# A change to a kernel

A Trainium2 kernel in raw Bass. Each change is traced through the code before it is run; then its result is given, and at the end why.

## The inputs

From the reference program:

~~~python
kernel_name = 'mk_macaron_d1_jaxref_r8_591c04'
~~~

The reference program's inputs, by name, type and shape:

~~~text
L0_attn_x: float32 [4, 512, 128]
L0_attn_Wa: float32 [128, 16]
L0_attn_ba: float32 [16]
L0_attn_We: float32 [128, 16]
L0_attn_be: float32 [16]
L0_attn_Wi: float32 [128, 128]
L0_attn_Wo: float32 [128, 128]
L0_attn_Wv: float32 [128, 128]
L0_attn_Wout: float32 [128, 128]
L0_attn_chi: float32 [16]
L0_attn_beta_p: float32 [16]
L0_attn_iv_p: float32 [16]
L0_attn_ov_p: float32 [16]
L0_ffn_gate_w: float32 [128, 8]
L0_ffn_Wg: float32 [8, 128, 256]
L0_ffn_Wu: float32 [8, 128, 256]
L0_ffn_Wd: float32 [8, 256, 128]
~~~

## The kernel

This version passes the check below. Parts that the changes do not touch are left out, as marked.

~~~python
import math
from contextlib import ExitStack
import concourse.bass as bass
from concourse import mybir
P = 128
F32 = mybir.dt.float32
F32R = mybir.dt.float32r
F16 = mybir.dt.float16
BF16 = mybir.dt.bfloat16
U32 = mybir.dt.uint32
I32 = mybir.dt.int32
ALU = mybir.AluOpType
ACT = mybir.ActivationFunctionType
AX = mybir.AxisListType
LOWEST = -3.0e38
LN_EPS = 1e-5
SUM_EPS = 1e-8
class Steps:
    def __init__(self, eng, sem, turn=0, per=0):
        self.eng, self.sem, self.before, self.n, self.per = eng, sem, turn * per, 0, per
    def did(self, ins):
        self.n += 1
        ins.then_inc(self.sem, 1)
    def settle(self):
        self.eng.wait_ge(self.sem, self.before + self.n)
    def end_turn(self):
        assert self.n == self.per, (self.n, self.per)
def macaron_block(nc, x_in, Wa, ba, We, be, Wi, Wo, Wv, Wout, chi, beta_p, iv_p, ov_p, gate_w, Wg, Wu, Wd, out):
    B, S, D = x_in.shape
    H = Wa.shape[1]
    DH = D // H
    E, _, I = Wg.shape
    K = max(1, int(S / E * 2))
    C = S // P
    CL = C // 2
    T = B * C
    BE = B * E
    MI = I // P
    G = 4
    HG = H // G
    PARTS = 4
    ROWS = PARTS * DH
    TILE = P // 2
    MAX_ROW = TILE - 1
    PAIRS = HG // 2
    VW = 32
    SCORE_SCALE = 1.0 / math.sqrt(DH)
    assert D == P and K == P and S == 512 and DH == 8 and H == 16 and MI == 2 and E == 8 and BE == 32
    with ExitStack() as ctx:
        def sb(name, shape, dt=F32):
            return ctx.enter_context(nc.sbuf_tensor(name, shape, dt))
        def sem(name):
            return ctx.enter_context(nc.semaphore(name))
        ident = sb("ident", [P, P])
        zeros = sb("zeros", [P, S], F16)
        token_row = sb("token_row", [P, S])
        ones_row = sb("ones_row", [1, 64])
        slot_row = sb("slot_row", [P, K], F16)
        earlier = sb("earlier", [P, P], F16)
        ones = sb("ones", [P, P], F16)
# ... lines 61 to 98 left out
        slot = sb("slot", [P, C, BE], F16)
# ... lines 100 to 115 left out
        q_stack, k_stack = stacks[:, 0], stacks[:, 1]
# ... lines 117 to 120 left out
        max_rows = sb("max_rows", [HG * C, 2, P], F32R)
        probs = sb("probs", [P, C, HG, S])
        pick = probs[:].rearrange("p k c s -> p (k c s)").bitcast(F16).rearrange("p (b c e s) -> p b c e s", b=B, c=C, e=E)
        heads_out = sb("heads_out", [P, 2, S])
        work = heads_out[0:2 * BE, :, 0:S // 2]
        den_a = sb("den_a", [P, C, HG])
        den_b = sb("den_b", [P, C, HG])
        den_r = sb("den_r", [P, C, HG])
        HEAD_COLS = DH + 2
        turned = sb("turned", [P, C, HG, HEAD_COLS])
        combined = sb("combined", [P, T, D])
        combinedT = xnT
        picked_hi, picked_lo = picked[:, 0], picked[:, 1]
# ... lines 134 to 141 left out
        parts_dram = nc.dram_tensor("parts_dram", [2, B, H, DH, PARTS, S], F32, kind="Internal").ap()
        k_rows_dram = nc.dram_tensor("k_rows_dram", [TILE - ROWS, G * PAIRS * S], F32, kind="Internal").ap()
        ps = ctx.enter_context(nc.psum_tensor("ps", [P, 8, 512], F32))
# ... lines 145 to 148 left out
        attention_consts = sem("attention_consts")
# ... lines 150 to 154 left out
        def by(n, name):
            return [sem(f"{name}{i}") for i in range(n)]
# ... lines 157 to 186 left out
        max_scores_ready = sem("max_scores_ready")
        max_taken = sem("max_taken")
        max_turned, max_rows_ready = sem("max_turned"), sem("max_rows_ready")
        scores_ready = sem("scores_ready")
        probs_ready = sem("probs_ready")
        probs_used = sem("probs_used")
        values_ready = sem("values_ready")
        heads_copied = sem("heads_copied")
        heads_turned = sem("heads_turned")
        heads_taken = sem("heads_taken")
        dens_summed, dens_ready, dens_inverted = sem("dens_summed"), sem("dens_ready"), sem("dens_inverted")
        dve_heads = sem("dve_heads")
        heads_normed = sem("heads_normed")
        combined_turned, combinedT_ready = sem("combined_turned"), sem("combinedT_ready")
        attention_out, x_attended = sem("attention_out"), sem("x_attended")
        MAX_RING = 4
        SCORE_BANKS = (4, 5, 7)
        RING = len(SCORE_BANKS)
# ... lines 205 to 208 left out
        MAX_UNITS = HG * C
        EXP_UNITS = C * HG
        STACK_DMAS = 2 * 2 * 16
        MAX_SLOT, HEADS_SLOT = 2, 11
        SLOTS = EXP_UNITS + 2
        def score_slot(u):
            return u + (u >= MAX_SLOT) + (u >= HEADS_SLOT - 1)
        def score_bank(slot):
            return SCORE_BANKS[slot % RING]
        def max_bank(u):
            return u % MAX_RING
        def exps_before(slot):
            back = slot - RING
            if back < 0:
                back += SLOTS
                return back - 2 - EXP_UNITS + 1
            return back - (back > MAX_SLOT) - (back > HEADS_SLOT) + 1
        def max_unit(u):
            return u // HG, (u + 1) % HG
        TURN_BANK, OUT_BANK = (0, 0, 0, 4), (1, 1, 1, 5)
        HEADS_AT, TURN_AT = 3, 4
        INVERT_AT = 13
        def after(i, o, per, more=0):
            return i * (2 * per) + (per * o + more)
        def pick_bank(n):
            return 2 + 2 * (n % 3)
        block = ctx.enter_context(nc.Block())
        @block.sync
        def _(sp):
# ... lines 238 to 240 left out
            def load_expert(l, e, u):
                sp.dma_start(w_gu[:, u:u + 1, 0, :], Wg.rearrange("e d i -> d e i")[:, bass.ds(e, 1), :]).then_inc(expert_loaded[l][u], 16)
                sp.dma_start(w_gu[:, u:u + 1, 1, :], Wu.rearrange("e d i -> d e i")[:, bass.ds(e, 1), :]).then_inc(expert_loaded[l][u], 16)
                sp.dma_start(wd_sb[:, u:u + 1], Wd.rearrange("e (m p) d -> p e m d", p=P)[:, bass.ds(e, 1)]).then_inc(expert_loaded[l][u], 16)
# ... lines 245 to 261 left out
            def load_experts(l):
                with sp.Fori(1, E // 2) as i:
                    for u in range(2):
                        sp.wait_ge(down_done[l], 2 * i + (u - 1))
                        load_expert(l, 2 * i + u, u)
            load_experts(0)
            def store_parts(b):
                for half, (parts, ready) in enumerate(((part_hi, qk_hi_ready), (part_lo, qk_lo_ready))):
                    for qk in range(2):
                        blocks = parts_dram[qk, b].rearrange("h d (m n) t -> m n (h d) t", m=2)
                        sp.wait_ge(ready, 2 * b + qk + 1)
                        twice = blocks[half] if qk == 0 else blocks[:, half]
                        sp.dma_start(twice.rearrange("n r t -> r n t"),
                                     parts[:, b % 2, qk, :].bitcast(F32).unsqueeze(1).broadcast_to([P, 2, S])).then_inc(parts_stored[b % 2][qk], 16)
            def load_stacks(b, g):
                for qk, stack in enumerate((q_stack, k_stack)):
                    rows = parts_dram[qk].rearrange("b (g pp jj) d a t -> g jj b (d a) pp t", g=G, pp=PAIRS)
                    for jj in range(2):
                        sp.dma_start(stack[TILE * jj:TILE * jj + ROWS, g].bitcast(F32),
                                     rows[g, jj, bass.ds(b, 1)].squeeze(0)).then_inc(stacks_loaded[g], 16)
            def load_max_rows(n, g):
                sp.wait_ge(max_rows_ready, n + 1)
                for jj in range(2):
                    row = q_stack[TILE * jj + MAX_ROW:TILE * jj + TILE, g]
                    sp.dma_start(row.bitcast(F32).rearrange("r pp (c t) -> r (pp c) t", c=C),
                                 max_rows[2 * C * jj:2 * C * (jj + 1), g % 2, :].bitcast(F32)).then_inc(max_rows_loaded[g], 16)
            sp.wait_ge(k_rows_stored, 32)
            sp.wait_ge(gate_up_done[0], 2 * MI * E)
# ... lines 290 to 306 left out
            with sp.Fori(0, B - 1) as b:
                for step in range(1, G + 1):
                    n = b * G + step
                    sp.wait_ge(scores_ready, n * EXP_UNITS + 1)
                    load_stacks(b + 1, (step + 3) % G)
                    load_max_rows(n + 1, (step + 1) % G)
# ... lines 313 to 323 left out
        def _(pool):
            for counter, start in head_starts:
                pool.sem_inc(counter, start)
            nc.gpsimd.memset(norm_eps[:], LN_EPS).then_inc(eps_made, 1)
            nc.gpsimd.memset(ident[:], 0.0).then_inc(pool_consts, 1)
            nc.gpsimd.memset(ones[:], 1.0).then_inc(pool_consts, 1)
            nc.gpsimd.memset(ones_row[:], 1.0).then_inc(ones_row_made, 1)
            pool.wait_ge(pool_consts, 1)
            nc.gpsimd.affine_select(out=ident[:], in_=ident[:], compare_op=ALU.not_equal, fill=1.0, base=0,
                                    pattern=[[-1, P]], channel_multiplier=1).then_inc(ident_made, 1)
            pool.wait_ge(pool_consts, 2)
            nc.gpsimd.affine_select(out=earlier[:], in_=ones[:], compare_op=ALU.is_gt, fill=0.0, base=0,
                                    pattern=[[1, P]], channel_multiplier=-1).then_inc(consts_made, 1)
            nc.gpsimd.iota(slot_row[:], pattern=[[1, K]], base=1, channel_multiplier=0,
                           allow_small_or_imprecise_dtypes=True).then_inc(consts_made, 1)
            nc.gpsimd.iota(token_row[:], pattern=[[1, S]], base=0, channel_multiplier=0,
                           allow_small_or_imprecise_dtypes=True).then_inc(consts_made, 1)
            nc.gpsimd.iota(row_i[:, 0:1], pattern=[[0, 1]], base=0, channel_multiplier=1).then_inc(consts_made, 1)
            nc.gpsimd.memset(zeros[:], 0.0).then_inc(consts_made, 1)
            nc.gpsimd.iota(facts[:, :, :, :, 0], pattern=[[0, C], [0, BE]], base=0, channel_multiplier=1,
                           allow_small_or_imprecise_dtypes=True).then_inc(consts_made, 1)
            nc.gpsimd.iota(facts[:, :, :, :, 1], pattern=[[P, C], [0, BE]], base=0, channel_multiplier=0,
                           allow_small_or_imprecise_dtypes=True).then_inc(consts_made, 1)
            def attention_constants():
                nc.gpsimd.memset(bias_row[:, 0:D], 0.0).then_inc(pool_consts, 1)
                nc.gpsimd.memset(v_ext[:], 0.0).then_inc(pool_consts, 1)
                pool.wait_ge(pool_consts, 4)
                nc.gpsimd.memset(v_ext[:, :, :, :, DH + 1:DH + 2], 1.0).then_inc(attention_consts, 1)
            def halves(l):
                for b in range(B):
                    t = slice(b * C, (b + 1) * C)
                    pool.wait_ge(xn_ready[2 * l], C * (b + 1))
                    nc.gpsimd.tensor_copy(xn_hi[:, t], xn[:, t]).then_inc(pool_halves[l], 1)
                    pool.wait_ge(pool_halves[l], b + 1)
                    nc.gpsimd.tensor_tensor(xn_lo[:, t], xn[:, t], xn_hi[:, t], ALU.subtract).then_inc(halves_ready[l], 1)
            def affinity_parts(l):
                parts = facts[:].rearrange("p (h cl) b e w -> p cl h (b e) w", cl=CL)
                aff = affinity[:].rearrange("p cl h b e -> p cl h (b e)")
                rest = residue[:].rearrange("p n cl h b e -> p n cl h (b e)")
                pool.wait_ge(affinity_ready[l], 1)
                sources = (aff, rest[:, 0], rest[:, 1])
                done = 0
                for n in range(3):
                    for cl in range(CL):
                        last = nc.gpsimd.tensor_copy(parts[:, cl, :, :, 2 + n], sources[n][:, cl])
                        last.then_inc(pool_facts[l] if n < 2 else facts_ready[l], 1)
                    if n < 2:
                        done += CL
                        pool.wait_ge(pool_facts[l], done)
                        for cl in range(CL):
                            nc.gpsimd.tensor_tensor(rest[:, n, cl], sources[n][:, cl], parts[:, cl, :, :, 2 + n], ALU.subtract).then_inc(pool_facts[l], 1)
                        done += CL
                        pool.wait_ge(pool_facts[l], done)
            def split_weights(l):
                def split(i, o):
                    u = o % 2
                    pool.wait_ge(w_hi_ready[l], after(i, o, 1, 1))
                    nc.gpsimd.tensor_tensor(w_lo[:, u].rearrange("p k i -> p (k i)"), w_gu[:, u].rearrange("p k i -> p (k i)"),
                                            w_hi[:, u].rearrange("p k i -> p (k i)").bitcast(F32), ALU.subtract).then_inc(w_lo_ready[l], 1)
                split(0, 0)
                split(0, 1)
                with pool.Fori(0, E // 2 - 1) as i:
                    for o in (2, 3):
                        split(i, o)
            halves(0)
            affinity_parts(0)
            split_weights(0)
            attention_constants()
            pool.wait_ge(attention_consts, 1)
            pool.wait_ge(gates_ready, 2)
            def extend_values(b, g):
                heads = slice(g * HG, (g + 1) * HG)
                ex = expression[:, bass.ds(b * C, C), heads].unsqueeze(3)
                v = vae[:, bass.ds(b * C, C), g * HG * DH:(g + 1) * HG * DH].rearrange("p c (j d) -> p c j d", d=DH)
                nc.gpsimd.tensor_tensor(v_ext[:, g, :, :, 0:DH], v, ex.broadcast_to([P, C, HG, DH]), ALU.mult).then_inc(values_ready, 1)
                nc.gpsimd.tensor_copy(v_ext[:, g, :, :, DH:DH + 1], ex).then_inc(values_ready, 1)
            def sum_dens(b, g):
                n = b * G + g
                pool.wait_ge(heads_taken, n + 1)
                zw = z_weight[:, bass.ds(b * C, C), g * HG:(g + 1) * HG]
                nc.gpsimd.tensor_tensor(den_a[:], turned[:, :, :, DH + 1], zw, ALU.mult).then_inc(dens_summed, 1)
                pool.wait_ge(dens_summed, n + 1)
                nc.gpsimd.tensor_tensor(den_b[:], turned[:, :, :, DH], den_a[:], ALU.add).then_inc(dens_ready, 1)
            def norm_heads(b, g):
                pool.wait_ge(dens_inverted, b * G + (g + 1))
                dst = combined[:, bass.ds(b * C, C), g * HG * DH:(g + 1) * HG * DH].rearrange("p c (j d) -> p c j d", j=HG)
                nc.gpsimd.tensor_tensor(dst, turned[:, :, :, 0:DH], den_r[:].unsqueeze(3).broadcast_to([P, C, HG, DH]),
                                        ALU.mult).then_inc(heads_normed, 1)
            for g in range(G):
                extend_values(0, g)
            with pool.Fori(0, B - 1) as b:
                for g in range(G):
                    sum_dens(b, g)
                    pool.wait_ge(probs_used, b * (C * G) + (C * g + 2 * C))
                    extend_values(b + 1, g)
                    norm_heads(b, g)
# ... lines 420 to 426 left out
        def _(act):
            def root(n, b):
                t = slice(b * C, (b + 1) * C)
                act.wait_ge(var_ready[n], C * (b + 1))
                nc.scalar.activation(std[:, t], mean_var[:, t, 1], ACT.Sqrt, bias=norm_eps[:]).then_inc(std_ready[n], 1)
            def copy_xnT(n, b):
                act.wait_ge(xn_turned[n], b + 1)
                nc.scalar.copy(xnT[:, b, :], ps[:, b, :]).then_inc(xnT_ready[n], 1)
            def rotation():
                act.wait_ge(attn_weights_loaded, 16 * 12)
                nc.scalar.activation(hp[:, 0:3], head_params[:, 0:3], ACT.Exp, scale=-1.0).then_inc(act_rot, 1)
                nc.scalar.activation(hp[:, 3:4], head_params[:, 3:4], ACT.Tanh).then_inc(act_rot, 1)
                act.wait_ge(rot_ready, 1)
                nc.scalar.activation(hp[:, 10:12], hp[:, 8:10], ACT.Sin).then_inc(act_rot, 1)
            def round_weights(l, i, o):
                u = o % 2
                act.wait_ge(expert_loaded[l][u], 48 * i + 48 * (o // 2) + 48)
                if o > 1:
                    act.wait_ge(gate_up_done[l], after(i, o, 2 * MI, -2 * MI))
                nc.scalar.copy(w_hi[:, u].rearrange("p k i -> p (k i)"), w_gu[:, u].rearrange("p k i -> p (k i)")).then_inc(w_hi_ready[l], 1)
            def route(l):
                act.wait_ge(shifted_ready[l], 1)
# ... lines 449 to 459 left out
            def experts(l):
                def silus(i, o):
                    for m in range(MI):
                        act.wait_ge(gate_up_done[l], after(i, o, 2 * MI, 2 * m + 1))
                        act.wait_ge(hidden_ready[l], after(i, o, MI, m + 1))
                        nc.scalar.activation(silu[:, m, :], ps[:, 4 + 2 * m, :], ACT.Silu).then_inc(silu_ready[l], 1)
                def copy_down(i, o):
                    act.wait_ge(down_done[l], after(i, o, 1, 1))
                    nc.scalar.copy(down_out[:], ps[:, 6, :]).then_inc(down_copied[l], 1)
                silus(0, 0)
                with act.Fori(0, E // 2 - 1) as i:
# ... lines 471 to 488 left out
            def copy_qk_hi(b):
                for qk in range(2):
                    act.wait_ge(qk_projected, 2 * b + qk + 1)
                    if b >= 2:
                        act.wait_ge(parts_stored[b % 2][qk], 32 * (b // 2))
                    nc.scalar.copy(part_hi[:, b % 2, qk, :], ps[:, 4 + qk, :]).then_inc(qk_hi_ready, 1)
            def copy_max_rows(n, slot):
                act.wait_ge(max_turned, n + 1)
                nc.scalar.copy(max_rows[:, slot, :], ps[0:HG * C, score_bank(MAX_SLOT), 0:P]).then_inc(max_rows_ready, 1)
            root(1, 0)
            copy_xnT(1, 0)
            root(1, 1)
# ... lines 501 to 511 left out
            nc.scalar.activation(gate_exp, vae[:, :, D:], ACT.Exp, scale=-1.0).then_inc(gate_exp_ready, 1)
            def copy_heads(n, slot):
                act.wait_ge(probs_used, n * C + 2 * C)
                act.wait_ge(heads_turned, n + 1)
                nc.scalar.copy(heads_out[:, slot, :], ps[:, 6, :]).then_inc(heads_copied, 1)
            def take_heads(n):
                act.wait_ge(heads_turned, n + 3)
                act.wait_ge(heads_normed, n + 1)
                heads = ps[:, score_bank(HEADS_SLOT), :].rearrange("p (c j w) -> p c j w", c=C, j=HG)
                nc.scalar.copy(turned[:], heads[:, :, :, 0:HEAD_COLS]).then_inc(heads_taken, 1)
            def attend(b, step, has_before, has_next):
                n, g = b * G + step, step % G
                for u in range(EXP_UNITS):
                    act.wait_ge(scores_ready, n * EXP_UNITS + (u + 2))
                    if u % HG == 0:
                        act.wait_ge(probs_used, n * C + (u // HG + 1))
                    nc.scalar.activation(probs[:, u // HG, u % HG, :], ps[:, score_bank(score_slot(u)), :],
                                         ACT.Exp, scale=SCORE_SCALE).then_inc(probs_ready, 1)
                    if u == MAX_SLOT - 1 and has_next:
                        copy_max_rows(n + 1, (g + 1) % 2)
                    if u == HEADS_SLOT - 2 and has_before:
                        take_heads(n - 1)
                    if u == HEADS_AT and has_before:
                        copy_heads(n - 1, (g - 1) % 2)
            attend(0, 0, False, True)
# ... lines 537 to 552 left out
        def _(dve):
            def norm_stats(n, b, steps):
                tiles = range(b * C, (b + 1) * C)
                for t in tiles:
                    steps.did(nc.vector.bn_stats(out=stats[:, t, :], in_=x[:, t, :]))
                steps.settle()
                for t in tiles:
                    nc.vector.bn_aggr(out=mean_var[:, t, :], in_=stats[:, t, :]).then_inc(var_ready[n], 1)
            def norm_apply(n, b, steps):
                t0 = slice(b * C, (b + 1) * C)
                dve.wait_ge(std_ready[n], b + 1)
                steps.did(nc.vector.reciprocal(rstd[:, t0], std[:, t0]))
                steps.settle()
                for t in range(b * C, (b + 1) * C):
                    nc.vector.tensor_scalar(xn[:, t, :], x[:, t, :], mean_var[:, t, 0:1], rstd[:, t:t + 1],
                                            ALU.subtract, ALU.mult).then_inc(xn_ready[n], 1)
            def rotation_angles(steps):
# ... lines 570 to 573 left out
                for s in range(2):
                    nc.vector.tensor_copy(swapped[:, :, s], straight[:, :, 1 - s]).then_inc(swap_ready, 1)
                steps.did(nc.vector.tensor_scalar(row_i[:, 1:2], row_i[:, 0:1], 4, None, ALU.bitwise_and))
                dve.wait_ge(act_rot, 2)
# ... lines 578 to 586 left out
                steps.settle()
                nc.vector.tensor_scalar(hp[:, 9:10], hp[:, 7:8], math.pi / 2, None, ALU.add).then_inc(rot_ready, 1)
            def rotation_rows(steps):
                steps.did(nc.vector.tensor_tensor(hp[:, 12:13], hp[:, 5:6], hp[:, 6:7], ALU.mult))
# ... lines 591 to 671 left out
                def make_place(i, o):
                    u = o % 2
                    dve.wait_ge(scatter_done[l], after(i, o, 1, 1))
                    for b in range(B):
                        nc.vector.tensor_scalar(place[:, u, b, :], token_row[:], indexT[:, b, bass.ds(2 * i + o, 1)], None,
                                                ALU.is_equal).then_inc(place_ready[l], 1)
                def gate_times_up(i, o):
                    u = o % 2
                    for m in range(MI):
                        dve.wait_ge(silu_ready[l], after(i, o, MI, m + 1))
                        dve.wait_ge(gate_up_done[l], after(i, o, 2 * MI, 2 * m + 2))
                        nc.vector.tensor_tensor(hidden[:, u, m, :], silu[:, m, :], ps[:, 5 - m, :], ALU.mult).then_inc(hidden_ready[l], 1)
                def weigh(i, o, before=True):
                    u = o % 2
                    dve.wait_ge(down_turned[l], after(i, o, 1, 1))
                    if before:
                        dve.wait_ge(scatter_ready[l], after(i, o, 2))
                    nc.vector.tensor_tensor(weighted[:], ps[:, 7, :].rearrange("p (b d) -> p b d", b=B),
                                            gateT[:, :, bass.ds(2 * i + o, 1)].broadcast_to([P, B, D]), ALU.mult).then_inc(weighted_ready[l], 1)
                    dve.wait_ge(weighted_ready[l], after(i, o, 1, 2))
                    dve.wait_ge(scatter_done[l], after(i, o, 1, 1))
                    nc.vector.tensor_copy(wy_hi[:, u], weighted[:]).then_inc(scatter_ready[l], 1)
                    dve.wait_ge(scatter_ready[l], after(i, o, 2, 1))
                    nc.vector.tensor_tensor(wy_lo[:, u], weighted[:], wy_hi[:, u].bitcast(F32), ALU.subtract).then_inc(scatter_ready[l], 1)
# ... lines 696 to 707 left out
            def add_moe(l, b):
                dve.wait_ge(moe_turned[l], b + 1)
                xs = x[:, b * C:(b + 1) * C, :].rearrange("p c d -> p (c d)")
                nc.vector.tensor_tensor(xs, xs, ps[:, 4 + b, :], ALU.add).then_inc(x_added[l], 1)
            def take_max(n, step, u):
                g = step % G
                qt, j = max_unit(u)
                dve.wait_ge(max_scores_ready, n * MAX_UNITS + (u + 1))
                col = 2 * (j % 2) + j // 2
                nc.vector.tensor_reduce(neg_max[:, g, col, qt:qt + 1], ps[:, max_bank(u), :], AX.X, ALU.max, negate=True).then_inc(max_taken, 1)
            def take_maxima(n, units):
                for u in units:
                    take_max(n, n, u)
# ... lines 721 to 729 left out
            def split_qk_lo(b):
                for qk in range(2):
                    dve.wait_ge(qk_hi_ready, 2 * b + qk + 1)
                    if b >= 2:
                        dve.wait_ge(parts_stored[b % 2][qk], 32 * (b // 2))
                    nc.vector.tensor_tensor(part_lo[:, b % 2, qk, :], ps[:, 4 + qk, :], part_hi[:, b % 2, qk, :].bitcast(F32),
                                            ALU.subtract).then_inc(qk_lo_ready, 1)
            def add_bias(b):
                for w in range(2):
                    n = 2 * b + w
                    dve.wait_ge(vae_projected, n + 1)
                    nc.vector.tensor_tensor(vae[:, 2 * n:2 * n + 2, :], ps[:, 6 + w, 0:2 * (D + 2 * H)].rearrange("p (t f) -> p t f", t=2),
                                            bias_row[:].unsqueeze(1).broadcast_to([P, 2, D + 2 * H]), ALU.add).then_inc(vae_ready, 1)
# ... lines 743 to 750 left out
                if b == B - 2:
                    split_qk_lo(0)
            norm_apply(1, B - 1, steps)
            dve.wait_ge(attention_consts, 1)
            add_bias(0)
            split_qk_lo(1)
            add_bias(1)
# ... lines 758 to 764 left out
            dve.wait_ge(gate_exp_ready, 1)
            nc.vector.tensor_scalar(gate_one, gate_exp, 1.0, None, ALU.add).then_inc(gate_one_ready, 1)
            dve.wait_ge(gate_one_ready, 1)
            nc.vector.reciprocal(expression[:], gate_one[:, :, H:]).then_inc(gates_ready, 1)
            nc.vector.tensor_scalar(z_weight[:], gate_one[:, :, 0:H], SUM_EPS, None, ALU.mult).then_inc(gates_ready, 1)
            dve.wait_ge(gates_ready, 2)
            def invert_dens(n):
                dve.wait_ge(dens_ready, n + 1)
                nc.vector.reciprocal(den_r[:], den_b[:]).then_inc(dens_inverted, 1)
            def norm_heads(b, g, steps):
                n = b * G + g
                dve.wait_ge(heads_turned, n + 3)
                o = ps[:, score_bank(HEADS_SLOT), :].rearrange("p (c j w) -> p c j w", c=C, j=HG)
                zw = z_weight[:, bass.ds(b * C, C), g * HG:(g + 1) * HG]
                steps.did(nc.vector.tensor_tensor(den_a[:], o[:, :, :, DH + 1], zw, ALU.mult))
                steps.settle()
                steps.did(nc.vector.tensor_tensor(den_b[:], o[:, :, :, DH], den_a[:], ALU.add))
                steps.settle()
                steps.did(nc.vector.reciprocal(den_r[:], den_b[:]))
                steps.settle()
                dst = combined[:, bass.ds(b * C, C), g * HG * DH:(g + 1) * HG * DH].rearrange("p c (j d) -> p c j d", j=HG)
                nc.vector.tensor_tensor(dst, o[:, :, :, 0:DH], den_r[:].unsqueeze(3).broadcast_to([P, C, HG, DH]),
                                        ALU.mult).then_inc(heads_normed, 1)
            def attend(b, step):
                n = b * G + step
                for u in range(MAX_UNITS):
                    take_max(n + 2, step + 2, u)
                    if u == INVERT_AT and step > 0:
                        invert_dens(n - 1)
# ... lines 794 to 797 left out
            def copy_combined(b):
                dve.wait_ge(combined_turned, b + 1)
                nc.vector.tensor_copy(combinedT[:, b, :], ps[:, TURN_BANK[b], :]).then_inc(combinedT_ready, 1)
            def add_attention(b):
                dve.wait_ge(attention_out, b + 1)
                xs = x[:, b * C:(b + 1) * C, :].rearrange("p c d -> p (c d)")
                nc.vector.tensor_tensor(xs, xs, ps[:, OUT_BANK[b], :], ALU.add).then_inc(x_attended, 1)
                dve.wait_ge(x_attended, b + 1)
                norm_stats(2, b, norm_steps)
# ... lines 807 to 830 left out
        def _(pe):
            def chunk(c):
                return slice(c * P, (c + 1) * P)
            def turn_xn(n, b):
                for c in range(C):
                    pe.wait_ge(xn_ready[n], C * b + c + 1)
                    last = nc.tensor.transpose(ps[:, b, chunk(c)], xn[:, C * b + c, :], ident[:])
                last.then_inc(xn_turned[n], 1)
            def logits(l, b):
                pe.wait_ge(xnT_ready[2 * l], b + 1)
                for c in range(C):
                    col = ((c % CL * 2 + c // CL) * B + b) * E
                    last = nc.tensor.matmul(ps[:, 4, col:col + E], xnT[:, b, chunk(c)], gate_sb[:], start=True, stop=True)
                last.then_inc(logits_ready[l], 1)
# ... lines 845 to 891 left out
                    def product(bank, k, cols):
                        nc.tensor.matmul(ps[:, bank, :], w_hi[:, u, k, cols], tokens_hi, start=True, stop=False)
                        nc.tensor.matmul(ps[:, bank, :], w_hi[:, u, k, cols], tokens_lo, start=False, stop=False)
                        nc.tensor.matmul(ps[:, bank, :], w_lo[:, u, k, cols], tokens_hi, start=False, stop=True).then_inc(gate_up_done[l], 1)
# ... lines 896 to 903 left out
                def down(i, o):
                    u = o % 2
                    pe.wait_ge(hidden_ready[l], after(i, o, MI, 2 * MI))
                    for m in range(MI):
                        last = nc.tensor.matmul(ps[:, 6, :], wd_sb[:, u, m, :], hidden[:, u, m, :], start=(m == 0), stop=(m == MI - 1))
                    last.then_inc(down_done[l], 1)
                def turn_down(i, o):
                    pe.wait_ge(down_copied[l], after(i, o, 1, 1))
                    pe.wait_ge(weighted_ready[l], after(i, o, 1, 1))
                    for b in range(B):
                        last = nc.tensor.transpose(ps[:, 7, chunk(b)], down_out[:, chunk(b)], ident[:])
                    last.then_inc(down_turned[l], 1)
                def scatter(i, o, final):
                    u = o % 2
                    pe.wait_ge(place_ready[l], after(i, o, B, B))
                    pe.wait_ge(scatter_ready[l], after(i, o, 2, 2))
                    for b in range(B):
                        nc.tensor.matmul(ps[:, b, :], wy_hi[:, u, b, :], place[:, u, b, :], start=False, stop=False, skip_group_check=True)
                        last = nc.tensor.matmul(ps[:, b, :], wy_lo[:, u, b, :], place[:, u, b, :], start=False, stop=final, skip_group_check=True)
                        if final:
                            last.then_inc(scattered[l], 1)
                    if not final:
                        last.then_inc(scatter_done[l], 1)
# ... lines 927 to 958 left out
            def project_qk(b):
                pe.wait_ge(xnT_ready[1], b + 1)
                if b == 0:
                    pe.wait_ge(x_added[0], 2)
                for qk, w in enumerate((wi_sb, wo_sb)):
                    if b > 0:
                        pe.wait_ge(qk_lo_ready, 2 * (b - 1) + qk + 1)
                    nc.tensor.matmul(ps[:, 4 + qk, :], w[:], xnT[:, b, :], start=True, stop=True).then_inc(qk_projected, 1)
            def project_vae(b):
                pe.wait_ge(xnT_ready[1], b + 1)
                if b == 0:
                    pe.wait_ge(x_added[0], B)
                for w in range(2):
                    if b > 0:
                        pe.wait_ge(vae_ready, 2 * (b - 1) + w + 1)
                    if b == 3 and w == 1:
                        pe.wait_ge(max_rows_ready, 1)
                    for c in range(2):
                        f = slice(c * (D + 2 * H), (c + 1) * (D + 2 * H))
                        last = nc.tensor.matmul(ps[:, 6 + w, f], xnT[:, b, chunk(2 * w + c)], wvae_sb[:], start=True, stop=True)
                    last.then_inc(vae_projected, 1)
# ... lines 980 to 989 left out
            def max_scores(n, step, u):
                g = step % G
                qt, j = max_unit(u)
                rows, pp = slice(TILE * (j % 2), TILE * (j % 2) + MAX_ROW), j // 2
                pe.wait_ge(max_taken, n * MAX_UNITS + (u + 1))
                nc.tensor.matmul(ps[:, max_bank(u), :], q_stack[rows, g, pp, chunk(qt)], k_stack[rows, g, pp, :],
                                 start=True, stop=True).then_inc(max_scores_ready, 1)
            def turn_max(n, g, step=None):
                pe.wait_ge(max_taken, n * MAX_UNITS + (MAX_UNITS + MAX_RING))
                if step is not None:
                    pe.wait_ge(probs_ready, (n - 1) * EXP_UNITS + (exps_before(MAX_SLOT) + RING))
                of_heads = neg_max[:, g].rearrange("p h c -> p (h c)")
                nc.tensor.transpose(ps[0:HG * C, score_bank(MAX_SLOT), 0:P], of_heads, ident[:]).then_inc(max_turned, 1)
            def scores(n, step, u, has_before, has_next):
                g, c, j = step % G, u // HG, u % HG
                slot = score_slot(u)
                if slot - RING == MAX_SLOT and has_next:
                    pe.wait_ge(max_rows_ready, n + 2)
                elif slot - RING == HEADS_SLOT and has_before:
                    pe.wait_ge(heads_taken, n)
                else:
                    pe.wait_ge(probs_ready, n * EXP_UNITS + (exps_before(slot) + RING))
                rows, pp = slice(TILE * (j % 2), TILE * (j % 2) + TILE), j // 2
                nc.tensor.matmul(ps[:, score_bank(slot), :], k_stack[rows, g, pp, chunk(c)], q_stack[rows, g, pp, :],
                                 start=True, stop=True).then_inc(scores_ready, 1)
            def products(n, g, c):
                pe.wait_ge(probs_ready, n * EXP_UNITS + (HG * c + HG + RING))
                if c == 0:
                    pe.wait_ge(values_ready, 2 * n + 2)
                    pe.wait_ge(heads_copied, n + 1)
                for j in range(HG):
                    last = nc.tensor.matmul(ps[32 * j:32 * j + 32, 6, :], v_ext[:, g, c, j, :], probs[:, c, j, :],
                                            start=(c == 0), stop=(c == C - 1))
                last.then_inc(probs_used, 1)
            def turn_heads(n, g, exps):
                pe.wait_ge(heads_copied, n + 2)
                pe.wait_ge(probs_ready, exps + RING)
                for qt in range(C):
                    last = nc.tensor.transpose(ps[:, score_bank(HEADS_SLOT), chunk(qt)], heads_out[:, g % 2, chunk(qt)], ident[:])
                last.then_inc(heads_turned, 1)
            def attend(b, step, first=False, last_batch=False):
                g, n = step % G, b * G + step
                pe.wait_ge(max_rows_loaded[g], (b + step // G) * 32 + 32)
                has_max = not last_batch or step < 2
                if has_max:
                    pe.wait_ge(stacks_loaded[(g + 2) % G], (b + (step + 2) // G) * STACK_DMAS + STACK_DMAS)
                has_next = not last_batch or step < G - 1
                for k in range(MAX_UNITS // 2):
                    scores(n, step, 2 * k, not first, has_next)
                    if has_max:
                        max_scores(n + 2, step + 2, 2 * k)
                    scores(n, step, 2 * k + 1, not first, has_next)
                    if has_max:
                        max_scores(n + 2, step + 2, 2 * k + 1)
                    if k == 0 and has_next:
                        turn_max(n + 1, (g + 1) % G, step)
                    if last_batch and step > 1:
                        done = 2 * (step - 2) + k // 4
                        if k % 4 == 0 and done < B - 1:
                            turn_combined(done)
                        if k % 4 == 2 and done < B - 1:
                            project_out(done)
                    if k == 1 and not first:
                        products(n - 1, (g - 1) % G, C - 1)
                    if k in (3, 5, 7):
                        products(n, g, k // 2 - 1)
                    if not first and k == TURN_AT:
                        turn_heads(n - 1, g - 1, n * EXP_UNITS + exps_before(HEADS_SLOT))
            def first_maxima(n, units):
                pe.wait_ge(stacks_loaded[n], STACK_DMAS)
                for u in units:
                    max_scores(n, n, u)
# ... lines 1062 to 1068 left out
            first_maxima(1, range(MAX_UNITS // 2))
            project_vae(3)
            first_maxima(1, range(MAX_UNITS // 2, MAX_UNITS))
            pe.wait_ge(vae_ready, 2 * B)
            pe.wait_ge(qk_lo_ready, 2 * B)
            attend(0, 0, first=True)
            with pe.Fori(0, B - 1) as b:
                for step in range(1, G + 1):
                    attend(b, step)
            def turn_combined(b):
                pe.wait_ge(heads_normed, G * (b + 1) + 1)
                if 0 < b < B - 1:
                    pe.wait_ge(combinedT_ready, b)
                for c in range(C):
                    last = nc.tensor.transpose(ps[:, TURN_BANK[b], chunk(c)], combined[:, C * b + c, :], ident[:])
                last.then_inc(combined_turned, 1)
            def project_out(b):
                pe.wait_ge(combinedT_ready, b + 1)
                if 0 < b < B - 1:
                    pe.wait_ge(x_attended, b)
                for c in range(C):
                    last = nc.tensor.matmul(ps[:, OUT_BANK[b], chunk(c)], combinedT[:, b, chunk(c)], w_rot[:], start=True, stop=True)
                last.then_inc(attention_out, 1)
            for step in range(1, G):
                attend(B - 1, step, last_batch=True)
            products(B * G - 1, G - 1, C - 1)
            turn_heads(B * G - 1, G - 1, B * G * EXP_UNITS)
            turn_xn(2, 0)
            turn_combined(3)
            project_out(3)
# ... lines 1099 to 1108 left out
_INS = ["L0_attn_x", "L0_attn_Wa", "L0_attn_ba", "L0_attn_We", "L0_attn_be", "L0_attn_Wi", "L0_attn_Wo", "L0_attn_Wv",
        "L0_attn_Wout", "L0_attn_chi", "L0_attn_beta_p", "L0_attn_iv_p", "L0_attn_ov_p", "L0_ffn_gate_w", "L0_ffn_Wg",
        "L0_ffn_Wu", "L0_ffn_Wd"]
_OUTS = [((4, 512, 128), "float32")]
def kernel(**inputs):
# ... lines 1114 to 1119 left out
    for name in _INS:
        a = _np.ascontiguousarray(inputs[name])
        arrays[f"in_{name}_dram"] = a
        args.append(nc.dram_tensor(f"in_{name}_dram", a.shape, _mybir.dt.from_np(a.dtype), kind="ExternalInput").ap())
    for i, (shape, dtype) in enumerate(_OUTS):
        dt = _mybir.dt.from_np(_np.dtype(dtype))
        args.append(nc.dram_tensor(f"out_{i}_dram", shape, dt, kind="ExternalOutput").ap())
# ... lines 1127 to 1131 left out
~~~

## The check

Each version is built for the chip and then run in the instruction-level simulator with its race detector on. The run must end, and the outputs must be finite and agree with the reference within bounds. A version can fail by a data race, a semaphore race, a deadlock, NaN or inf, wrong values, a read of memory that it has not written, or a refusal by the build. The simulator fills memory that was never written with NaN and refuses most reads of bytes that still belong to an earlier tile. The race detector takes semaphore waits and drains, with what follows from them, as order. Queue order serves between TensorE's matmuls and transposes, except in the row-tile case below; on another engine it does not order a compute instruction's write after an earlier compute instruction's read, whatever the distance. It also counts as data races, when nothing orders them, two engines on one PSUM bank and 32-partition quadrant, reads included; two matmuls from different row tiles of one tiling mode into one bank and quadrant; and two Pool instructions in which different Q7 cores both read or both write the same 16 partitions, the cores being counted from each operand's start partition. A wait on an engine's compute instruction covers its earlier compute instructions. Most reads of SBUF or PSUM bytes last written under another tensor's name are refused, padding included.

## Change 1, to the kernel above

~~~diff
--- before.py
+++ after.py
@@ -54,6 +54,7 @@
         ident = sb("ident", [P, P])
         zeros = sb("zeros", [P, S], F16)
         token_row = sb("token_row", [P, S])
+        used_first = sb("used_first", [P, P])
         ones_row = sb("ones_row", [1, 64])
         slot_row = sb("slot_row", [P, K], F16)
         earlier = sb("earlier", [P, P], F16)
@@ -127,6 +128,7 @@
         den_b = sb("den_b", [P, C, HG])
         den_r = sb("den_r", [P, C, HG])
         HEAD_COLS = DH + 2
+        TURNED = C * HG * HEAD_COLS
         turned = sb("turned", [P, C, HG, HEAD_COLS])
         combined = sb("combined", [P, T, D])
         combinedT = xnT
@@ -209,24 +211,16 @@
         MAX_UNITS = HG * C
         EXP_UNITS = C * HG
         STACK_DMAS = 2 * 2 * 16
-        MAX_SLOT, HEADS_SLOT = 2, 11
-        SLOTS = EXP_UNITS + 2
-        def score_slot(u):
-            return u + (u >= MAX_SLOT) + (u >= HEADS_SLOT - 1)
-        def score_bank(slot):
-            return SCORE_BANKS[slot % RING]
+        def score_bank(step, u):
+            return SCORE_BANKS[(EXP_UNITS * step + u) % RING]
         def max_bank(u):
             return u % MAX_RING
-        def exps_before(slot):
-            back = slot - RING
-            if back < 0:
-                back += SLOTS
-                return back - 2 - EXP_UNITS + 1
-            return back - (back > MAX_SLOT) - (back > HEADS_SLOT) + 1
+        def exps_before(n, step, u):
+            return n * EXP_UNITS + (u + 1 + (RING - 1 if step == 1 and u == 0 else 0))
         def max_unit(u):
             return u // HG, (u + 1) % HG
         TURN_BANK, OUT_BANK = (0, 0, 0, 4), (1, 1, 1, 5)
-        HEADS_AT, TURN_AT = 3, 4
+        HEADS_AT, TURN_AT, TAKE_AT = 3, 2, 5
         INVERT_AT = 13
         def after(i, o, per, more=0):
             return i * (2 * per) + (per * o + more)
@@ -347,6 +341,10 @@
             def attention_constants():
                 nc.gpsimd.memset(bias_row[:, 0:D], 0.0).then_inc(pool_consts, 1)
                 nc.gpsimd.memset(v_ext[:], 0.0).then_inc(pool_consts, 1)
+                straight = ident[:].rearrange("p (j w) -> p j w", j=HG)
+                used = HG * HEAD_COLS
+                for at, columns in ((slice(0, used), straight[:, :, 0:HEAD_COLS]), (slice(used, P), straight[:, :, HEAD_COLS:])):
+                    nc.gpsimd.tensor_copy(used_first[:, at].rearrange("p (j w) -> p j w", j=HG), columns).then_inc(attention_consts, 1)
                 pool.wait_ge(pool_consts, 4)
                 nc.gpsimd.memset(v_ext[:, :, :, :, DH + 1:DH + 2], 1.0).then_inc(attention_consts, 1)
             def halves(l):
@@ -389,7 +387,7 @@
             affinity_parts(0)
             split_weights(0)
             attention_constants()
-            pool.wait_ge(attention_consts, 1)
+            pool.wait_ge(attention_consts, 3)
             pool.wait_ge(gates_ready, 2)
             def extend_values(b, g):
                 heads = slice(g * HG, (g + 1) * HG)
@@ -494,7 +492,7 @@
                     nc.scalar.copy(part_hi[:, b % 2, qk, :], ps[:, 4 + qk, :]).then_inc(qk_hi_ready, 1)
             def copy_max_rows(n, slot):
                 act.wait_ge(max_turned, n + 1)
-                nc.scalar.copy(max_rows[:, slot, :], ps[0:HG * C, score_bank(MAX_SLOT), 0:P]).then_inc(max_rows_ready, 1)
+                nc.scalar.copy(max_rows[:, slot, :], ps[0:HG * C, 6, 2 * P:3 * P]).then_inc(max_rows_ready, 1)
             root(1, 0)
             copy_xnT(1, 0)
             root(1, 1)
@@ -517,20 +515,20 @@
             def take_heads(n):
                 act.wait_ge(heads_turned, n + 3)
                 act.wait_ge(heads_normed, n + 1)
-                heads = ps[:, score_bank(HEADS_SLOT), :].rearrange("p (c j w) -> p c j w", c=C, j=HG)
-                nc.scalar.copy(turned[:], heads[:, :, :, 0:HEAD_COLS]).then_inc(heads_taken, 1)
+                heads = ps[:, 6, 0:TURNED].rearrange("p (c j w) -> p c j w", c=C, j=HG)
+                nc.scalar.copy(turned[:], heads).then_inc(heads_taken, 1)
             def attend(b, step, has_before, has_next):
                 n, g = b * G + step, step % G
                 for u in range(EXP_UNITS):
                     act.wait_ge(scores_ready, n * EXP_UNITS + (u + 2))
                     if u % HG == 0:
                         act.wait_ge(probs_used, n * C + (u // HG + 1))
-                    nc.scalar.activation(probs[:, u // HG, u % HG, :], ps[:, score_bank(score_slot(u)), :],
+                    nc.scalar.activation(probs[:, u // HG, u % HG, :], ps[:, score_bank(step, u), :],
                                          ACT.Exp, scale=SCORE_SCALE).then_inc(probs_ready, 1)
-                    if u == MAX_SLOT - 1 and has_next:
+                    if u == TAKE_AT and has_before:
+                        take_heads(n - 1)
+                    if u == TAKE_AT and has_next:
                         copy_max_rows(n + 1, (g + 1) % 2)
-                    if u == HEADS_SLOT - 2 and has_before:
-                        take_heads(n - 1)
                     if u == HEADS_AT and has_before:
                         copy_heads(n - 1, (g - 1) % 2)
             attend(0, 0, False, True)
@@ -751,7 +749,7 @@
                 if b == B - 2:
                     split_qk_lo(0)
             norm_apply(1, B - 1, steps)
-            dve.wait_ge(attention_consts, 1)
+            dve.wait_ge(attention_consts, 3)
             add_bias(0)
             split_qk_lo(1)
             add_bias(1)
@@ -774,7 +772,7 @@
             def norm_heads(b, g, steps):
                 n = b * G + g
                 dve.wait_ge(heads_turned, n + 3)
-                o = ps[:, score_bank(HEADS_SLOT), :].rearrange("p (c j w) -> p c j w", c=C, j=HG)
+                o = ps[:, 6, 0:TURNED].rearrange("p (c j w) -> p c j w", c=C, j=HG)
                 zw = z_weight[:, bass.ds(b * C, C), g * HG:(g + 1) * HG]
                 steps.did(nc.vector.tensor_tensor(den_a[:], o[:, :, :, DH + 1], zw, ALU.mult))
                 steps.settle()
@@ -971,7 +969,7 @@
                 for w in range(2):
                     if b > 0:
                         pe.wait_ge(vae_ready, 2 * (b - 1) + w + 1)
-                    if b == 3 and w == 1:
+                    if b == 3 and w == 0:
                         pe.wait_ge(max_rows_ready, 1)
                     for c in range(2):
                         f = slice(c * (D + 2 * H), (c + 1) * (D + 2 * H))
@@ -994,38 +992,35 @@
                 pe.wait_ge(max_taken, n * MAX_UNITS + (u + 1))
                 nc.tensor.matmul(ps[:, max_bank(u), :], q_stack[rows, g, pp, chunk(qt)], k_stack[rows, g, pp, :],
                                  start=True, stop=True).then_inc(max_scores_ready, 1)
-            def turn_max(n, g, step=None):
+            def turn_max(n, g, copied=None):
                 pe.wait_ge(max_taken, n * MAX_UNITS + (MAX_UNITS + MAX_RING))
-                if step is not None:
-                    pe.wait_ge(probs_ready, (n - 1) * EXP_UNITS + (exps_before(MAX_SLOT) + RING))
+                if copied is not None:
+                    pe.wait_ge(heads_copied, copied)
                 of_heads = neg_max[:, g].rearrange("p h c -> p (h c)")
-                nc.tensor.transpose(ps[0:HG * C, score_bank(MAX_SLOT), 0:P], of_heads, ident[:]).then_inc(max_turned, 1)
-            def scores(n, step, u, has_before, has_next):
+                nc.tensor.transpose(ps[0:HG * C, 6, 2 * P:3 * P], of_heads, ident[:]).then_inc(max_turned, 1)
+            def scores(n, step, u):
                 g, c, j = step % G, u // HG, u % HG
-                slot = score_slot(u)
-                if slot - RING == MAX_SLOT and has_next:
-                    pe.wait_ge(max_rows_ready, n + 2)
-                elif slot - RING == HEADS_SLOT and has_before:
-                    pe.wait_ge(heads_taken, n)
-                else:
-                    pe.wait_ge(probs_ready, n * EXP_UNITS + (exps_before(slot) + RING))
+                pe.wait_ge(probs_ready, exps_before(n, step, u))
                 rows, pp = slice(TILE * (j % 2), TILE * (j % 2) + TILE), j // 2
-                nc.tensor.matmul(ps[:, score_bank(slot), :], k_stack[rows, g, pp, chunk(c)], q_stack[rows, g, pp, :],
+                nc.tensor.matmul(ps[:, score_bank(step, u), :], k_stack[rows, g, pp, chunk(c)], q_stack[rows, g, pp, :],
                                  start=True, stop=True).then_inc(scores_ready, 1)
-            def products(n, g, c):
+            def products(n, g, c, first=False, has_next=True):
                 pe.wait_ge(probs_ready, n * EXP_UNITS + (HG * c + HG + RING))
                 if c == 0:
                     pe.wait_ge(values_ready, 2 * n + 2)
-                    pe.wait_ge(heads_copied, n + 1)
+                    if not first:
+                        pe.wait_ge(heads_taken, n)
+                    if has_next:
+                        pe.wait_ge(max_rows_ready, n + 2)
                 for j in range(HG):
                     last = nc.tensor.matmul(ps[32 * j:32 * j + 32, 6, :], v_ext[:, g, c, j, :], probs[:, c, j, :],
                                             start=(c == 0), stop=(c == C - 1))
                 last.then_inc(probs_used, 1)
-            def turn_heads(n, g, exps):
+            def turn_heads(n, g):
                 pe.wait_ge(heads_copied, n + 2)
-                pe.wait_ge(probs_ready, exps + RING)
                 for qt in range(C):
-                    last = nc.tensor.transpose(ps[:, score_bank(HEADS_SLOT), chunk(qt)], heads_out[:, g % 2, chunk(qt)], ident[:])
+                    at = HG * HEAD_COLS * qt
+                    last = nc.tensor.transpose(ps[:, 6, at:at + P], heads_out[:, g % 2, chunk(qt)], used_first[:])
                 last.then_inc(heads_turned, 1)
             def attend(b, step, first=False, last_batch=False):
                 g, n = step % G, b * G + step
@@ -1035,14 +1030,16 @@
                     pe.wait_ge(stacks_loaded[(g + 2) % G], (b + (step + 2) // G) * STACK_DMAS + STACK_DMAS)
                 has_next = not last_batch or step < G - 1
                 for k in range(MAX_UNITS // 2):
-                    scores(n, step, 2 * k, not first, has_next)
+                    scores(n, step, 2 * k)
                     if has_max:
                         max_scores(n + 2, step + 2, 2 * k)
-                    scores(n, step, 2 * k + 1, not first, has_next)
+                    scores(n, step, 2 * k + 1)
                     if has_max:
                         max_scores(n + 2, step + 2, 2 * k + 1)
-                    if k == 0 and has_next:
-                        turn_max(n + 1, (g + 1) % G, step)
+                    if k == TURN_AT and has_next:
+                        turn_max(n + 1, (g + 1) % G, None if first else n + 1)
+                    if k == TURN_AT and not first:
+                        turn_heads(n - 1, g - 1)
                     if last_batch and step > 1:
                         done = 2 * (step - 2) + k // 4
                         if k % 4 == 0 and done < B - 1:
@@ -1052,9 +1049,7 @@
                     if k == 1 and not first:
                         products(n - 1, (g - 1) % G, C - 1)
                     if k in (3, 5, 7):
-                        products(n, g, k // 2 - 1)
-                    if not first and k == TURN_AT:
-                        turn_heads(n - 1, g - 1, n * EXP_UNITS + exps_before(HEADS_SLOT))
+                        products(n, g, k // 2 - 1, first, has_next)
             def first_maxima(n, units):
                 pe.wait_ge(stacks_loaded[n], STACK_DMAS)
                 for u in units:
@@ -1069,6 +1064,7 @@
             first_maxima(1, range(MAX_UNITS // 2))
             project_vae(3)
             first_maxima(1, range(MAX_UNITS // 2, MAX_UNITS))
+            pe.wait_ge(attention_consts, 3)
             pe.wait_ge(vae_ready, 2 * B)
             pe.wait_ge(qk_lo_ready, 2 * B)
             attend(0, 0, first=True)
@@ -1092,7 +1088,7 @@
             for step in range(1, G):
                 attend(B - 1, step, last_batch=True)
             products(B * G - 1, G - 1, C - 1)
-            turn_heads(B * G - 1, G - 1, B * G * EXP_UNITS)
+            turn_heads(B * G - 1, G - 1)
             turn_xn(2, 0)
             turn_combined(3)
             project_out(3)
~~~

### Trace

1. Hunks in diff order.
- New `used_first` [P, P] F32, 512 B per partition, and the constant `TURNED` = 4·4·10 = 160.
- Slot arithmetic is replaced by `score_bank(step, u)` and `exps_before(n, step, u)` over banks 4, 5, 7. `TURN_AT` becomes 2, and `TAKE_AT` = 5 is new.
- Pool makes two copies of `ident` columns into `used_first`, each incrementing `attention_consts`. Waits on it go from 1 to 3.
- ACT `copy_max_rows` reads bank 6, columns 256:384, `take_heads` reads bank 6, columns 0:160, and both run at u = 5.
- DVE `norm_heads` reads bank 6.
- PE: the `project_vae(3)` wait moves to w = 0. `turn_max` and `turn_heads` write bank 6. `scores` waits once. `products` waits on `heads_taken` and `max_rows_ready`. A new `attention_consts` wait precedes `attend(0, 0)`.

2. `used_first`: who orders the read of `ident`? The copies wait on no `ident_made`, and consecutive Pool instructions are no barrier between Q7 cores, as the Trainium skill states in its GPSIMD reference. However, `halves(0)` runs earlier on Pool with `pool.wait_ge(pool_halves[l], b + 1)`. That waits for a Pool copy issued after the `affine_select` on `ident`, and a wait covers the engine's earlier instructions. The read is ordered. Operands are F32 in SBUF, starting at partition 0, with disjoint writes. Shapes: 4×10 = 40 columns, then 4×22 = 88; 40 + 88 = 128, so all is written.

3. `attention_consts`: copies +2, final memset +1, so 3 requires all three. The memset follows `pool_consts` ≥ 4, a count that the copies do not touch. Pool, DVE and PE wait for 3. Pool reaches this code without needing attention, so the PE wait adds no cycle.

4. Values in `turn_heads`. Column 10j+w of `used_first` is identity column 32j+w. The output is `in.T @ identity`, so output column 10j+w receives head row 32j+w. Writes cover 0:128, 40:168, 80:208, 120:248. Each later one overwrites only the 88 unneeded columns, leaving 0:40, 40:80, 80:120, 120:160 correct. PE queue order serves for these overlaps, and all use K = 128. The end, 248, stays below 256, where max rows start. The views with w = 10 in `take_heads` and `norm_heads` match. Data and permutation are both F32.

5. Score banks. Step 0 uses indices u%3. At step 1, u = 0 has index 16%3 = 1; step 0's last has index 15%3 = 0, so continuity holds. Across the loop edge, step 4 ends at 79%3 = 1 and the next step 1 starts at 1 too. Is that bank still being read? `exps_before` gives n·16 + 1 + 2 = n·16 + 3. With the head start of RING = 3, implied by the `+ RING` in other waits, that demands every earlier exp. For u = 1 and 2 the prior exps are therefore done. For u = 3, n·16 + 4 means exp 0 is done, and it held the same index. In the middle, u = 7 waits n·16 + 8, five exps, covering u = 4. This order also separates the alternating row tiles in one bank. ACT calls the same formula with its own `step`; its loop lines are left out.

6. Bank 6, steady step n, PE order: `products(n-1, 3)` at k = 1; `turn_max(n+1)`, then `turn_heads(n-1)` at k = 2; `products(n, 0)` at k = 3. Is an open accumulation group cut by a start flag? Group n−1 closes at k = 1 before the transposes. Group n opens at k = 3 and continues at k = 5, 7 and the next step's k = 1, with no transpose between. The Trainium skill's PSUM page warns that a second `first_mm` clears an open group's bits; none occurs here.

7. Readers of bank 6. ACT `copy_heads(n-1)` after exp 3 waits for all products of n−1. `turn_max` gets `copied` = n + 1; with `heads_copied` starting at 1, that is copies 0..n−1. `turn_heads(n-1)` waits the same value. ACT then reads after `heads_turned` ≥ n + 2 (head start 2, so turns 0..n−1) and `max_turned` ≥ n + 2. PE writes neither region until `products(n, 0)`, which waits for `heads_taken` ≥ n and `max_rows_ready` ≥ n + 2; take n−1 and copy n+1 give exactly these. No PE write meets an ACT read.

8. First trip: `turn_max(1)` has no `copied`. Earlier readers are `add_bias`, covered by `vae_ready` ≥ 8, and `copy_max_rows(0)`, covered by the w = 0 wait of `project_vae(3)`. `products(0, 0)` skips `heads_taken` and waits `max_rows_ready` ≥ 2. The first `turn_max(0)` call is left out; formerly it wrote bank 7, whose w = 1 reader in `add_bias` follows the w = 0 reader of bank 6 on DVE, so an order covering the former covers the latter.

9. Deadlock? At k = 2 PE has issued scores 0..5, enough for ACT to reach exp 5, and `products(n-1, 3)`, which `copy_heads` needs. `take_heads(n-1)` also needs `heads_normed` of n−2: DVE inverts n−2 in step n−1 at u = 13, whose max scores are issued by then at k = 6; Pool's wait there reaches only `products(n-2, 3)`. ACT continues, PE proceeds to k = 3. SP loads max rows n+1 after u = 5 of n, before `attend` n+1 waits. At step 1's first score, waiting for all old exps needs scores and products already issued, besides what the takes and copies need. No cycle is visible.

10. WAR. `turned`: `heads_normed` covers Pool's readers. `max_rows` slot (n+1)%2: its DMA for n−1 was awaited through `max_rows_loaded` by PE before `turn_max`. `heads_out`: `heads_turned` still guards reuse.

11. Last trip, n = 15: no `turn_max`, so `has_next` false drops the matching wait. The tail `products(15, 3)`, then `turn_heads(15)` waits `heads_copied` ≥ 17, all copies. DVE reads bank 6 after `heads_turned` ≥ 18. `turn_combined(3)` writes bank 4 after all exps and waits for `heads_normed`. Printed tail writes use banks 0, 4, 5, besides bank 6.

12. Forecast: no fault found. The riskiest access is the bank-6 reuse by `products(n, 0)`, closed by the pair `heads_taken` ≥ n and `max_rows_ready` ≥ n + 2. Remaining doubt lies in left-out lines and in the permutation used as transpose identity. The version should pass.

Verdict before the run: it passes the check (chance of passing: 86 in 100).

### Result

The version failed with a data race.

~~~text
PsumBankConflict: PSUM bank conflict (core 0): PE WRITE(ps) and the earlier DVE READ(ps) both use PSUM bank 0, partitions 0-31, and nothing orders them: the earlier instruction is DVE instruction #550 and engine PE is only synchronized with DVE instructions through #549.
Prior Instruction I-2479 : DVE TensorReduce wait:S[max_scores_ready]>=253 out=[dt.float32@neg_max_set+59:[[64, 128], [1, 1]]] in=[dt.float32@ps_set:[[4096, 128], [1, 512]]] op=AluOpType.max axis=AxisListType.X negate=True  update:S[max_taken]++1
Current Instruction I-4415 :  PE Matmult wait:S[heads_normed]>=5 out=[dt.float32@ps_set:[[4096, 128], [1, 128]]] in=[dt.float32@ident_set:[[128, 128], [1, 128]], dt.float32@combined_set:[[2048, 128], [1, 128]]] start_tensor_calc=True stop_tensor_calc=True is_transpose=True tile_size=(128, 128) tile_position=(0, 0) 
~~~

## Trying a fix

In the message, DVE's wait `max_scores_ready` >= 253 is n = 15, u = 12 in `take_max`, which reads bank `max_bank(12)` = 0. PE's wait `heads_normed` >= 5 is `turn_combined(0)`, which writes bank 0 at k = 0 of step 2 in the last batch. The last `max_scores` waits for `max_taken` >= 256; less the head start of `MAX_RING` = 4, that covers 252 takes, only through u = 11. Formerly `turn_max(15)` came first at k = 0 and waited for 15 * 16 + 20 = 260, all takes. The new `if k == TURN_AT and has_next:` moves it to k = 2, after the transpose. The repair here is to give `turn_combined(0)` that wait itself. Moving `turn_max` back to k = 0 would undo the bank-6 schedule. `project_out(0)`, on bank 1, still follows `turn_max` at k = 2, and also the added wait.

~~~diff
--- before.py
+++ after.py
@@ -1074,4 +1074,6 @@
             def turn_combined(b):
                 pe.wait_ge(heads_normed, G * (b + 1) + 1)
+                if b == 0:
+                    pe.wait_ge(max_taken, B * G * MAX_UNITS + MAX_RING)
                 if 0 < b < B - 1:
                     pe.wait_ge(combinedT_ready, b)
~~~

The count is 4 * 4 * 16 + 4 = 260, which `turn_max(15)` already demands two iterations later, so it is reachable. All max scores of n = 15 are issued in the preceding step, and the DVE reductions need nothing from `turn_combined(0)`, so no cycle should arise. Later writes to banks 0 to 3 follow in PE order. The remaining risk is a second fault in the tail or in left-out lines, hidden until now by this one. Chance of passing: 88 in 100.

The patched version passed the check.

The run confirms that the added wait removes the reported conflict and that no second fault shows in the check; the patched version was not run on a chip. The patch cures the fault and keeps the whole change. It orders slightly more than bank 0 needs: that takes a count of 257 (253 takes plus the head start of 4), while 260 also holds `turn_combined(0)` for the takes of units 13 to 15. No other printed place needs mending.

## Why change 1 failed

The deciding rule, from the check's text and the Trainium skill's PSUM page, is that TensorE and VectorE need ordering per bank and quadrant. Before the change, the `max_taken` wait inside `turn_max`, earlier in PE's stream, protected the transpose.

On a chip an overlap would raise `PSUM_COLLISION`, and a late take could read transposed heads instead of scores. Whether timing makes them meet is not run.

The trace in hindsight. No step visited the fault. Step 1 noted "`TURN_AT` becomes 2" and that `turn_max` writes bank 6, but no step asked what else relied on its wait at k = 0. Of the `turn_combined` calls, step 11 traced only `turn_combined(3)`, and of the banks it said "Printed tail writes use banks 0, 4, 5". It passed over `turn_combined(0)`, which runs inside `attend(B - 1, 2)`.

The assumption was that unchanged calls keep their order. The printed code showed otherwise: the old `if k == 0 and has_next` stood just above the block that holds `if k % 4 == 0 and done < B - 1`, and `turn_combined(0)` itself waits only on `heads_normed`. Asking which take of bank 0 comes last, and which wait still covers it, exposes the gap.

Step 12's "no fault found" therefore falls. The bank-6 and score-ring counts in steps 5 to 8 hold on recount, and the patched version leaves them as they are.

To carry over. When a call containing a semaphore wait moves later in an engine's stream, list the instructions that it no longer precedes. For each one, check that the waits still before it order it after every conflicting access of another engine (in PSUM per bank and quadrant, in SBUF mostly per byte), and of its own engine where queue order does not serve.
